# A change to a kernel

A Trainium2 kernel in raw Bass. Each change is traced through the code before it is run; then its result is given, and at the end why.

## The inputs

The reference program's inputs, by name, type and shape:

~~~text
x: float32 [8, 256, 128]
ctx_1024: float32 [8, 512, 128]
mask_Bx1x1xS2_ff0: float32 [8, 1, 1, 512]
L0_xattn_W_qkv: float32 [128, 384]
L0_xattn_W_self_out: float32 [128, 128]
L0_xattn_W_q: float32 [128, 128]
L0_xattn_W_kv: float32 [128, 256]
L0_xattn_W_cross_out: float32 [128, 128]
L0_xattn_W1: float32 [128, 512]
L0_xattn_b1: float32 [512]
L0_xattn_W2: float32 [512, 128]
L0_xattn_b2: float32 [128]
L0_xattn_ln1_scale: float32 [128]
L0_xattn_ln1_bias: float32 [128]
L0_xattn_ln2_scale: float32 [128]
L0_xattn_ln2_bias: float32 [128]
L0_xattn_ln3_scale: float32 [128]
L0_xattn_ln3_bias: float32 [128]
L1_xattn_Wq: float32 [128, 128]
L1_xattn_bq: float32 [128]
L1_xattn_Wk: float32 [128, 128]
L1_xattn_bk: float32 [128]
L1_xattn_Wv: float32 [128, 128]
L1_xattn_bv: float32 [128]
L1_xattn_Wf: float32 [128, 128]
L1_xattn_bf: float32 [128]
L1_xattn_ln_gamma: float32 [128]
L1_xattn_ln_beta: float32 [128]
L2_xattn_Wq: float32 [128, 128]
L2_xattn_Wk: float32 [128, 128]
L2_xattn_Wv: float32 [128, 128]
L2_xattn_Wo: float32 [128, 128]
L2_xattn_gamma: float32 [128]
L2_xattn_beta: float32 [128]
L3_xattn_trans_W: float32 [256, 128]
L3_xattn_trans_b: float32 [128]
~~~

## The kernel

This version passes the check below. Parts that the changes do not touch are left out, as marked.

~~~python
from contextlib import ExitStack
import numpy as np
import concourse.bass as bass
from concourse import mybir
from concourse.alu_op_type import AluOpType as ALU
B, LQ, LK, D = 8, 256, 512, 128
NH, DH = 16, 8
NPAIR, NQUAD = NH // 2, NH // 4
QT, KT = LQ // 128, LK // 128
F = 512
GROUPS = 8
HB = 64
R_MAX, R_MASK = 48, 51
NEG = -1.0e9
Q_PARTS = (0, 0, 0, 1, 1, 2)
K_PARTS = (0, 1, 2, 0, 1, 0)
N_PS, N_PST, N_PM = 3, 2, 3
# ... lines 18 to 24 stand in the diff
    ("NMT", "s"): (0.3, 0.3), ("NMT", "c"): (0.3, 0.3), ("NMT", "d"): (0.3, 0.3),
    ("PV", "s"): (0.3, 1.1), ("PV", "c"): (0.3, 1.1), ("PV", "d"): (0.3, 1.1),
# ... lines 27 to 40 stand in the diff
            put(k + 2, p, *[("ST", T, n, q, u) for u in range(ST_UNITS[T])])
# ... lines 42 to 65 stand in the diff
        k, T = 8 * B + 4 * m, TURN[m % 2]
        put(k - 7, 2, ("XS", T, m, 0, 0), ("CL", 0, m, 0, 0))
        put(k - 6, 2, ("XT", T, m, 0, 0), ("CT", 0, m, 0, 0), [("G1", T, m, u, 0) for u in range(3)])
        put(k - 5, 2, ("L1S", T, m, 0, 0), ("L1S", T, m, 1, 0), ("L1T", T, m, 0, 0), ("L1T", T, m, 1, 0), ("K", T, m, 0, 0))
# ... lines 70 to 78 stand in the diff
        put(k + 10, 2, ("L3T", T, m, 0, 0), ("L3T", T, m, 1, 0), ("L3A", T, m, 0, 0))
# ... lines 80 to 86 stand in the diff
    marks = [(lo + (hi - lo) * (k + 0.5) / len(groups), n, k, g)
             for n, ((lo, hi), groups) in enumerate(lanes) for k, g in enumerate(groups)]
    return [x for *_, g in sorted(marks, key=lambda m: m[:3]) for x in g]
MISC = {"NMT", "PV", "LNT", "QK", "K", "Q", "V", "OUTA", "OUTB", "OUTC", "CT", "FF1", "FF2", "WT", "XT", "G1", "L1S",
        "L1T", "L1A", "L1O", "YT", "CT3", "Y2T", "L3S", "L3T", "L3A", "L3H"}
class Counts:
    def __init__(self):
# ... lines 94 to 96 left out
        self.pt_used, self.mx_used = [0, 0], [0, 0]
        self.quads = {"s": 0, "c": 0, "d": 0}
        self.writes = {"s": 0, "k": 0, "q": 0}
        self.st_mark, self.done = {}, {}
        self.nT = {}
        self.last_load = {}
# ... lines 103 to 108 stand in the diff
        if T in ("s", "c", "d") and kind in ("S", "NM", "NMT", "ST", "PV", "QL", "KL", "QKL", "V", "OUTA", "OUTB", "OUTC"):
            if key not in self.nT:
                self.nT[key] = self.quads[T]
                self.quads[T] += 1
            r["t"] = self.nT[key]
        if kind == "PVC":
            r["bank"], r["pt"] = N_PM - 1, self.nT[(phase, "pt", T, n, q)]
        elif kind == "PV" and u:
            r["bank"] = N_PM - 1
        elif kind in MISC:
# ... lines 119 to 125 left out
            self.done[(phase, kind, T, n, q)] = (b, self.misc_used[b])
        if kind == "S":
            b = self.s % N_PS
            self.s += 1
# ... lines 130 to 142 stand in the diff
            r["bank"], r["free"] = b, self.st_used[b]
# ... lines 144 to 155 stand in the diff
            r["w"] = self.writes[w]
            self.writes[w] += 1
            self.nT[(phase, "w", w, T, n)] = r["w"]
        if kind in ("QKW", "QKL", "KW", "KL", "QW", "QL"):
            r["w"] = self.nT[(phase, "w", {"QK": "s", "K": "k", "Q": "q"}[kind[:-1]], T, n)]
# ... lines 161 to 177 stand in the diff
        kind, T, n, q, u = step
        p = phase
        if kind == "QK":
            return {"in": (p, "LNT", 0, n, 0)}
        if kind == "Q":
            return {"in": (p, "LNT", 1, n, 0)} if p == 1 else {"in": (p, "YT", T, n, 0)}
        if kind == "V":
            return {"in": (p, "LNT", 0, n, 0)} if T == "s" else {"in": (p, "CT", 0, n, 0)}
        if kind == "K":
            return {"in": (p, "CT", 0, n, 0)}
# ... lines 188 to 195 left out
        if kind == "LNS":
            src = {1: (1, "OUTC", "s", n, 0), 2: (1, "OUTC", "c", n, 0), 3: (2, "L1O", TURN[n % 2], n, 0), 4: (2, "OUTC", TURN[n % 2], n, 0)}.get(T)
# ... lines 198 to 261 left out
def program(nc, a, out):
# ... lines 263 to 266 left out
    with ExitStack() as ctx:
        def sb(name, shape, dt=f32):
            return ctx.enter_context(nc.sbuf_tensor(name, shape, dt))
        def sem(name):
            return ctx.enter_context(nc.semaphore(name))
# ... lines 272 to 276 left out
        half = sb("half", [128, 2])
# ... lines 278 to 289 left out
        bv4 = sb("bv4", [1, KT, D])
        bfb = sb("bfb", [128, D])
# ... lines 292 to 304 stand in the diff
        qone = first[0:16, LK // 2:LK // 2 + LQ // 2].bitcast(bf16)
        mx = [sb(f"mx{k}", [128, QT, 2, 2]) for k in range(2)]
# ... lines 307 to 310 left out
        width = {"s": 2 * LQ, "k": LK, "q": LQ}
        full32 = {w: sb(f"f32_{w}", [128, width[w]]) for w in "skq"}
        rest32 = {w: sb(f"r32_{w}", [128, width[w]]) for w in "skq"}
        split = {w: sb(f"split_{w}", [128, 3, width[w]], bf16) for w in "skq"}
# ... lines 315 to 321 stand in the diff
        zt = [sb(f"zt{w}", [128, QT, D]) for w in range(5)]
        nxT = [sb(f"nxT{w}", [128, LQ]) for w in range(3)]
        hT = sb("hT", [128, F // 128, LQ])
        cin, cin3 = sb("cin", [128, KT, D]), sb("cin3", [128, KT, D])
        ctxT = {T: sb(f"ctxT_{T}", [128, LK]) for T in "cd"}
        ctxT3 = sb("ctxT3", [128, LK])
        xl1, xb1, xo1 = (sb(n, [128, QT, D]) for n in ("xl1", "xb1", "xo1"))
        xT1, q1T, k1T, v1 = sb("xT1", [128, LQ]), sb("q1T", [128, LQ]), sb("k1T", [128, LK]), sb("v1", [128, KT, D])
        nm1, rs1, rr1 = sb("nm1", [128, QT]), sb("rs1", [128, QT]), sb("rr1", [128, QT])
        P1, P1T, attT = sb("P1", [128, QT, LK]), sb("P1T", [128, KT, LQ]), sb("attT", [128, LQ])
        y1 = {T: sb(f"y1_{T}", [128, QT, D]) for T in "cd"}
        yT1 = sb("yT1", [128, LQ])
        y1b = {T: sb(f"y1b_{T}", [128, QT, D]) for T in "cd"}
# ... lines 335 to 341 left out
        PS, PST, PM = ([ctx.enter_context(nc.psum_tensor(f"{name}{k}", [128, 512], f32)) for k in range(n)]
                       for name, n in (("PS", N_PS), ("PST", N_PST), ("PM", N_PM)))
        scr = {w: nc.dram_tensor(f"scr_{w}", [GROUPS, 128, n], bf16).ap() for w, n in (("sq", LQ), ("sk", LQ), ("q", LQ), ("k", LK))}
        mscr = nc.dram_tensor("mscr", [B, 3, LK], bf16).ap()
        xs = nc.dram_tensor("xs", [B, 128, QT, D], f32).ap()
        s_full, s_free = [sem(f"s_full{k}") for k in range(N_PS)], [sem(f"s_free{k}") for k in range(N_PS)]
        st_full, st_free = [sem(f"st_full{k}") for k in range(N_PST)], [sem(f"st_free{k}") for k in range(N_PST)]
        m_full, m_free = [sem(f"m_full{k}") for k in range(N_PM)], [sem(f"m_free{k}") for k in range(N_PM)]
        pv_done = [sem(f"pv_done{k}") for k in range(2)]
# ... lines 351 to 358 stand in the diff
        rstd_ok = [sem(f"rstd_ok{w}") for w in range(5)]
        z_ok = [sem(f"z_ok{w}") for w in range(5)]
        y_ok = {3: sem("y_ok3"), 4: sem("y_ok4")}
        x_in, xr_in, c_in, xs_in, c3_in = sem("x_in"), sem("xr_in"), sem("c_in"), sem("xs_in"), sem("c3_in")
        x1b_ok, xb_ok, y1b_ok = sem("x1b_ok"), sem("xb_ok"), {T: sem(f"y1b_ok_{T}") for T in "cd"}
        xs_out = sem("xs_out")
        nm1_ok, nm3_ok = sem("nm1_ok"), sem("nm3_ok")
        rr3_ok, p3_ok = sem("rr3_ok"), sem("p3_ok")
        th_ok, ob_ok, out_ok = sem("th_ok"), sem("ob_ok"), sem("out_ok")
        mask_in = sem("mask_in")
        w_in = [sem(f"w_in{k}") for k in range(3)]
        mask_split, zero_c, wqk_c = sem("mask_split"), sem("zero_c"), sem("wqk_c")
        id_ok, setup_v, setup_p, scr_const, mscr_ok = (sem(n) for n in ("id_ok", "setup_v", "setup_p", "scr_const", "mscr_ok"))
        chains = {e: sem(f"chain_{e}") for e in ("dve", "pool", "act")}
        class Chain:
            def __init__(self, eng, name):
                self.eng, self.sem, self.at = eng, chains[name], 0
            def __call__(self, ins):
                self.at += 1
                ins.then_inc(self.sem, 1)
                self.eng.wait_ge(self.sem, self.at)
            def restart(self):
                if self.at:
                    self.eng.sem_clear(self.sem)
                self.at = 0
        passed = sem("passed")
        def apart(eng):
            eng.sem_inc(passed, 1)
        def walk(eng, table, chain=None):
            for times, steps in parts:
                mine = [x for x in steps if x[0][0] in table]
                if not mine:
                    continue
                if chain:
                    chain.restart()
                if times == 1:
                    for s, r, phase in mine:
                        table[s[0]](s, {x: v[0] for x, v in r.items()}, phase)
                    continue
                with eng.Fori(0, times) as i:
                    for s, r, phase in mine:
                        table[s[0]](s, {x: v[0] if v[1] == 0 else i * v[1] + v[0] for x, v in r.items()}, phase)
                    if chain:
                        chain.restart()
        loads = ([], [], [])
        def load(dst, src, group=1):
# ... lines 405 to 417 left out
        for kt in range(KT):
# ... lines 419 to 435 left out
        def _(sp):
            for dst, src in loads[0]:
                sp.dma_start(dst, src).then_inc(w_in[0], 16)
            def step_ld(s, r, p):
                if s[3] == 0:
                    sp.wait_ge(setup_p, 1)
                    for name, src, n in (("sq", qone, LQ), ("sk", kone, LQ), ("q", qone, LQ), ("k", kone, LK)):
                        for j in range(2):
                            dst = scr[name].rearrange("g (j i p) n -> j g i p n", j=2, p=8)[j, 6:8]
                            sp.dma_start(dst, src[:, 0:n].rearrange("r (o n) -> r o n", o=1).to_broadcast([16, NPAIR, n])).then_inc(scr_const, 16)
                    return
                for group, (dst, src) in later[per_step * (s[3] - 1):per_step * s[3]]:
                    sp.dma_start(dst, src, allow_slow_non_contiguous=dst.shape[0] == 128 and dst.shape[-1] == F // 128).then_inc(w_in[group], 16)
            def step_wb(s, r, p):
                sp.wait_ge(zero_c, 4)
            def step_wt(s, r, p):
                sp.wait_ge(mask_split, 1)
                sp.dma_start(mscr, mkp).then_inc(mscr_ok, 16)
            def put(w, name, src, groups, lo=0):
                g, k = groups[0], len(groups)
                sp.dma_start(scr[name][g:g + k].rearrange("g r n -> r g n"), src).then_inc(scr_in[w], 16)
# ... lines 457 to 459 left out
                put(w, name, split[w][:, 2:3, off:off + n], (5,))
            def put_k(w, name, n, off=0):
# ... lines 462 to 484 stand in the diff
                sp.dma_start(xln[:, :, :], x_dram[r["n"]]).then_inc(x_in, 16)
            def step_xr(s, r, p):
                sp.wait_ge(m_free[r["prev_b"]], r["prev"])
                apart(sp)
                sp.dma_start(xr[:, :, :], x_dram[r["n"]]).then_inc(xr_in, 16)
            def step_cl(s, r, p):
                sp.wait_ge(m_free[r["prev_b"]], r["prev"])
                apart(sp)
# ... lines 493 to 503 left out
            def step_qkw(s, r, p):
                scratch_free("s", r)
                put_q("s", "sq", LQ)
                put_k("s", "sk", LQ, off=LQ)
            def step_qkl(s, r, p):
# ... lines 509 to 511 left out
                apart(sp)
                sp.wait_ge(st_free[0], r["e0"])
# ... lines 514 to 521 stand in the diff
                if p == 2:
                    if s[2] == 0:
                        sp.wait_ge(mscr_ok, 16)
                    for j in range(2):
                        dst = scr["k"].rearrange("g (j i p) n -> g j i p n", j=2, p=8)[6, j, 3:6]
                        sp.dma_start(dst, mscr[r["n"]].rearrange("t (o n) -> t o n", o=1).to_broadcast([3, 8, LK])).then_inc(mask_in, 16)
            def step_kl(s, r, p):
                sp.wait_ge(scr_in["k"], (r["w"] + 1) * 48)
                apart(sp)
                if p == 2:
                    sp.wait_ge(mask_in, (r["n"] + 1) * 32)
                    apart(sp)
                sp.wait_ge(st_free[0], r["e0"])
# ... lines 535 to 541 stand in the diff
            def step_ql(s, r, p):
                sp.wait_ge(scr_in["q"], (r["w"] + 1) * 48)
                apart(sp)
                sp.wait_ge(st_free[0], r["e0"])
# ... lines 546 to 558 stand in the diff
                apart(sp)
                sp.dma_start(xs[r["n"]], x3[:, :, :]).then_inc(xs_out, 16)
            def step_l3h(s, r, p):
                sp.wait_ge(ob_ok, r["n"] + 1)
                apart(sp)
                sp.dma_start(o_dram[r["n"]], ob[:, :, :]).then_inc(out_ok, 16)
            walk(sp, {"LD": step_ld, "WB": step_wb, "WT": step_wt, "XLN": step_xln, "XR": step_xr, "CL": step_cl, "CL3": step_cl3, "XS": step_xs, "QKW": step_qkw,
                      "QKL": step_qkl, "KW": step_kw, "KL": step_kl, "QW": step_qw, "QL": step_ql, "NMT": step_nmt,
# ... lines 567 to 569 left out
        def _(pool):
            chain = Chain(pool, "pool")
# ... lines 572 to 576 left out
            pool.memset(half[:, :], -0.5).then_inc(id_ok, 1)
# ... lines 578 to 590 left out
            pool.memset(QA["c"][:, :, :, :], 0.0).then_inc(zero_c, 1)
# ... lines 592 to 594 left out
            def step_wt(s, r, p):
                pool.wait_ge(w_in[2], n_w[2])
            def parts_of(w, r):
                chain(pool.tensor_tensor(rest32[w][:, :], full32[w][:, :], split[w][:, 0, :], ALU.subtract))
                chain(pool.tensor_copy(split[w][:, 1, :], rest32[w][:, :]))
                pool.tensor_tensor(split[w][:, 2, :], rest32[w][:, :], split[w][:, 1, :], ALU.subtract).then_inc(split_done[w], 1)
            def step_split(s, r, p):
                w = {"QK": "s", "K": "k", "Q": "q"}[s[0]]
                pool.wait_ge(m_free[r["bank"]], r["free"] + 1)
                apart(pool)
                parts_of(w, r)
# ... lines 606 to 612 stand in the diff
                pool.affine_select(out=d, in_=d, compare_op=ALU.is_ge, fill=0.0, base=0,
                                   pattern=[[0, 2], [1, 128]], channel_multiplier=-1).then_inc(causal_cut, 1)
            def step_lns(s, r, p):
                w = s[1]
                pool.wait_ge(stats[w], r["n"] + 1)
                apart(pool)
                chain(pool.tensor_scalar(ve[w][:, :], mv[w][:, :, 1], 1e-6 if w < 3 else 1e-5, None, ALU.add))
                pool.tensor_tensor(rstd[w][:, :], ve[w][:, :], half[:, :], ALU.pow).then_inc(rstd_ok[w], 1)
# ... lines 621 to 657 left out
            walk(pool, {"WT": step_wt, "QK": step_split, "K": step_split, "Q": step_split, "ST": step_st, "LNS": step_lns,
                        "X1B": step_x1b, "Y1B": step_y1b, "XS": step_xs, "LNG": step_lng, "L3H": step_l3h}, chain)
        @block.scalar
        def _(act):
            act.wait_ge(w_in[0], n_w[0])
            act.wait_ge(setup_v, 1)
            def step_wb(s, r, p):
                act.wait_ge(w_in[1], n_w[1])
                act.wait_ge(zero_c, 4)
# ... lines 667 to 673 stand in the diff
                n = 256 if T == "s" and u % 2 else 512
                act.activation(PT[par][:, u // 2, u % 2, 0:n], PST[r["bank"]][:, 0:n], ACT.Exp).then_inc(st_free[r["bank"]], 1)
            def step_lnt(s, r, p):
# ... lines 677 to 680 left out
            def step_split(s, r, p):
                w = {"QK": "s", "K": "k", "Q": "q"}[s[0]]
# ... lines 683 to 685 left out
                per = 96 if w == "s" else 48
# ... lines 687 to 692 stand in the diff
                T = s[1]
                n = KTS[T] * D
                act.activation(V1[T][:, 0:KTS[T], :, 0:DH], bank[:, 0:n].rearrange("k (t h d) -> k t h d", h=NH, d=DH), ACT.Copy).then_inc(free, 1)
            def step_outb(s, r, p):
                act.wait_ge(m_full[r["bank"]], r["full"])
                act.activation(cnT[:, :], PM[r["bank"]][:, 0:LQ], ACT.Copy).then_inc(m_free[r["bank"]], 1)
            def step_ct3(s, r, p):
                act.wait_ge(m_full[r["bank"]], r["full"])
                act.activation(ctxT3[:, :], PM[r["bank"]][:, 0:LK], ACT.Copy).then_inc(m_free[r["bank"]], 1)
            def step_xt(s, r, p):
                act.wait_ge(m_full[r["bank"]], r["full"])
                act.activation(xT1[:, :], PM[r["bank"]][:, 0:LQ], ACT.Copy).then_inc(m_free[r["bank"]], 1)
            def step_yt(s, r, p):
                act.wait_ge(m_full[r["bank"]], r["full"])
                act.activation(yT1[:, :], PM[r["bank"]][:, 0:LQ], ACT.Copy).then_inc(m_free[r["bank"]], 1)
            def step_y2t(s, r, p):
                act.wait_ge(m_full[r["bank"]], r["full"])
                act.activation(y2T[:, :], PM[r["bank"]][:, 0:LQ], ACT.Copy).then_inc(m_free[r["bank"]], 1)
            def step_l1a(s, r, p):
                act.wait_ge(m_full[r["bank"]], r["full"])
                act.activation(attT[:, :], PM[r["bank"]][:, 0:LQ], ACT.Copy).then_inc(m_free[r["bank"]], 1)
            def step_l3a(s, r, p):
                act.wait_ge(m_full[r["bank"]], r["full"])
                act.activation(tiT[:, :], PM[r["bank"]][:, 0:LQ], ACT.Copy).then_inc(m_free[r["bank"]], 1)
            def step_ct(s, r, p):
                dst = ctxT["c" if p == 1 else TURN[s[2] % 2]]
                act.wait_ge(m_full[r["bank"]], r["full"])
                act.activation(dst[:, :], PM[r["bank"]][:, :], ACT.Copy).then_inc(m_free[r["bank"]], 1)
# ... lines 721 to 736 left out
            def step_l1s(s, r, p):
                act.wait_ge(m_full[r["bank"]], r["full"])
                bank, free = PM[r["bank"]], m_free[r["bank"]]
                qt = s[3]
                act.wait_ge(nm1_ok, r["n"] * QT + qt + 1)
                act.activation(P1[:, qt, :], bank[:, :], ACT.Exp, bias=nm1[:, qt:qt + 1], accum_out=rs1[:, qt:qt + 1]).then_inc(free, 1)
            def step_l3s(s, r, p):
# ... lines 744 to 746 left out
                qt = s[3]
                act.activation(P3[:, qt, :], bank[:, :], ACT.Exp, bias=nm3[:, qt:qt + 1], accum_out=rs3[:, qt:qt + 1]).then_inc(free, 1)
            def step_l3n(s, r, p):
                act.wait_ge(rr3_ok, r["n"] + 1)
                for qt in range(QT):
                    ins = act.activation(P3[:, qt, :], P3[:, qt, :], ACT.Copy, scale=rr3[:, qt:qt + 1])
                ins.then_inc(p3_ok, 1)
# ... lines 754 to 760 stand in the diff
        @block.vector
        def _(dve):
            chain = Chain(dve, "dve")
            chain(dve.memset(V1["d"][:, :, :, :], 0.0))
            chain(dve.memset(V1["d"][:, :, :, DH:DH + 1], 1.0))
            chain(dve.memset(QA["d"][:, :, :, :], 0.0))
            chain(dve.memset(ones1[:, :], 1.0))
            dve.wait_ge(w_in[0], n_w[0])
            scale = float(np.float32(1.0) / np.sqrt(np.float32(DH)))
            def permuted(dst, src, by):
# ... lines 771 to 776 left out
            def step_wb(s, r, p):
# ... lines 778 to 781 left out
            def step_wt(s, r, p):
                dve.wait_ge(w_in[2], n_w[2])
                chain(dve.tensor_scalar(mk, mk, NEG, None, ALU.mult))
                chain(dve.tensor_copy(mkp[:, 0, :], mk))
                chain(dve.tensor_tensor(mkr, mk, mkp[:, 0, :], ALU.subtract))
                chain(dve.tensor_copy(mkp[:, 1, :], mkr))
# ... lines 788 to 791 left out
                permuted(wkp[2], bank[:, 128:256], 1.0)
# ... lines 793 to 799 stand in the diff
                dve.wait_ge(s_full[r["bank"]], r["free"] + 1)
                if T == "s":
                    dve.sem_inc(passed, 1)
                    pp, j = u // 2, u % 2
                    dve.tensor_tensor_reduce(out=junk[:, r["bank"], 0:128], in0=bank[:, 0:128], in1=causal[:, 128:256], scale=1.0, scalar=-3.0e38,
                                             op0=ALU.add, op1=ALU.max, accum_out=mx[par][:, 0, j, pp:pp + 1])
                    dve.tensor_tensor_reduce(out=junk[:, r["bank"], 128:384], in0=bank[:, 128:384], in1=causal[:, :], scale=1.0, scalar=-3.0e38,
                                             op0=ALU.add, op1=ALU.max, accum_out=mx[par][:, 1, j, pp:pp + 1]).then_inc(free, 1)
                else:
# ... lines 809 to 815 stand in the diff
                dve.sem_inc(passed, 1)
                chain(dve.tensor_scalar(nms[par][:, :, :, 0, :], mx[par][:, :, :, :], -1.0, None, ALU.mult))
                chain(dve.scalar_tensor_tensor(nr[par][:, :, :, :], mx[par][:, :, :, :], -1.0, nms[par][:, :, :, 0, :], ALU.mult, ALU.subtract))
                chain(dve.tensor_copy(nms[par][:, :, :, 1, :], nr[par][:, :, :, :]))
                dve.tensor_tensor(nms[par][:, :, :, 2, :], nr[par][:, :, :, :], nms[par][:, :, :, 1, :],
                                  ALU.subtract).then_inc(nm_split[par], 1)
# ... lines 822 to 833 stand in the diff
                if w == 0:
                    dve.wait_ge(x_in, 16 * (r["n"] + 1))
# ... lines 836 to 844 stand in the diff
                src = {0: xln, 1: x1, 2: x2, 3: xo1, 4: xo2}[w]
# ... lines 846 to 848 left out
                for t in range(QT):
                    ins = dve.tensor_scalar(zt[w][:, t, :], src[:, t, :], mv[w][:, t, 0:1], rstd[w][:, t:t + 1], ALU.subtract, ALU.mult)
                ins.then_inc(z_ok[w], 1)
            def step_outa(s, r, p):
# ... lines 853 to 882 left out
            def step_l1t(s, r, p):
                dve.wait_ge(m_full[r["bank"]], r["full"])
                bank, free = PM[r["bank"]], m_free[r["bank"]]
                qt = s[3]
                dve.tensor_copy(P1T[:, :, qt * 128:qt * 128 + 128], bank[:, :].rearrange("k (t q) -> k t q", t=KT)).then_inc(free, 1)
# ... lines 888 to 908 left out
            def step_l3h(s, r, p):
                dve.wait_ge(m_full[r["bank"]], r["full"])
                bank, free = PM[r["bank"]], m_free[r["bank"]]
# ... lines 912 to 918 stand in the diff
        def _(pe):
# ... lines 920 to 922 left out
            def transposed(bank, blocks):
                for k, src in enumerate(blocks):
                    ins = pe.transpose(bank[:, 128 * k:128 * k + 128], src, ident[:, :])
                return ins
            def mm(out_, l, m, first=True, last=True):
                return pe.matmul(out_, l, m, start=first, stop=True, skip_group_check=True)
            def step_wb(s, r, p):
# ... lines 930 to 932 left out
            def step_wt(s, r, p):
                pe.wait_ge(w_in[2], n_w[2])
                pe.wait_ge(m_free[r["bank"]], r["free"])
# ... lines 936 to 956 stand in the diff
                o = bank[0:12, 0:128].bitcast(bf16)
                for qt in range(QT):
# ... lines 959 to 980 stand in the diff
                    if T == "s":
# ... lines 982 to 986 left out
                for c in range(4):
                    pp, j = c // 2, c % 2
                    lhs = V1[T][:, kt, 4 * q + c, :]
                    if T == "s" and kt == 1:
# ... lines 991 to 996 left out
                if kt == KTS[T] - 1:
                    ins.then_inc(pv_done[par], 1)
            def step_lnt(s, r, p):
# ... lines 1000 to 1003 left out
            def step_qk(s, r, p):
# ... lines 1005 to 1007 left out
                bank, fullsem = PM[r["bank"]], m_full[r["bank"]]
                mm(bank[:, 0:LQ], wqp["s"][:, :], nxT[0][:, :])
                mm(bank[:, LQ:2 * LQ], wkp["s"][:, :], nxT[0][:, :]).then_inc(fullsem, 1)
            def step_q(s, r, p):
# ... lines 1012 to 1014 left out
                bank, fullsem = PM[r["bank"]], m_full[r["bank"]]
                mm(bank[:, 0:LQ], wqp[p][:, :], (nxT[1] if p == 1 else yT1)[:, :]).then_inc(fullsem, 1)
            def step_k(s, r, p):
# ... lines 1018 to 1020 left out
                bank, fullsem = PM[r["bank"]], m_full[r["bank"]]
                mm(bank[:, :], wkp[p][:, :], ctxT[s[1]][:, :]).then_inc(fullsem, 1)
            def step_v(s, r, p):
# ... lines 1024 to 1026 left out
                bank, fullsem = PM[r["bank"]], m_full[r["bank"]]
                T = s[1]
                src = nxT[0] if T == "s" else ctxT[T]
# ... lines 1030 to 1033 left out
            def step_outa(s, r, p):
                if r["in_b"] != r["bank"]:
                    pe.wait_ge(m_free[r["in_b"]], r["in"])
                qt = s[3]
                pe.wait_ge(m_free[r["bank"]], r["free"])
                transposed(PM[r["bank"]], [CT[s[1]][:, g, 128 * qt:128 * qt + 128] for g in range(NQUAD)]).then_inc(m_full[r["bank"]], 1)
# ... lines 1040 to 1048 left out
                bank, fullsem = PM[r["bank"]], m_full[r["bank"]]
# ... lines 1050 to 1061 left out
                bank, fullsem = PM[r["bank"]], m_full[r["bank"]]
# ... lines 1063 to 1070 left out
                bank, fullsem = PM[r["bank"]], m_full[r["bank"]]
# ... lines 1072 to 1087 left out
                bank, fullsem = PM[r["bank"]], m_full[r["bank"]]
# ... lines 1089 to 1098 left out
            def step_l1s(s, r, p):
# ... lines 1100 to 1102 left out
                bank, fullsem = PM[r["bank"]], m_full[r["bank"]]
                mm(bank[:, :], q1T[:, 128 * s[3]:128 * s[3] + 128], k1T[:, :]).then_inc(fullsem, 1)
# ... lines 1105 to 1113 left out
                bank, fullsem = PM[r["bank"]], m_full[r["bank"]]
# ... lines 1115 to 1121 left out
                bank, fullsem = PM[r["bank"]], m_full[r["bank"]]
# ... lines 1123 to 1137 left out
            def step_l3s(s, r, p):
# ... lines 1139 to 1143 left out
                bank, fullsem = PM[r["bank"]], m_full[r["bank"]]
                mm(bank[:, :], y2T[:, 128 * s[3]:128 * s[3] + 128], ctxT3[:, :]).then_inc(fullsem, 1)
# ... lines 1146 to 1153 left out
                bank, fullsem = PM[r["bank"]], m_full[r["bank"]]
# ... lines 1155 to 1161 left out
                bank, fullsem = PM[r["bank"]], m_full[r["bank"]]
# ... lines 1163 to 1191 left out
~~~

## The check

Each version is built for the chip and then run in the instruction-level simulator with its race detector on. The run must end, and the outputs must be finite and agree with the reference within bounds. A version can fail by a data race, a semaphore race, a deadlock, NaN or inf, wrong values, a read of memory that it has not written, or a refusal by the build. The simulator fills memory that was never written with NaN and refuses most reads of bytes that still belong to an earlier tile. The race detector takes semaphore waits and drains, with what follows from them, as order. Queue order serves between TensorE's matmuls and transposes, except in the row-tile case below; on another engine it does not order a compute instruction's write after an earlier compute instruction's read, whatever the distance. It also counts as data races, when nothing orders them, two engines on one PSUM bank and 32-partition quadrant, reads included; two matmuls from different row tiles of one tiling mode into one bank and quadrant; and two Pool instructions in which different Q7 cores both read or both write the same 16 partitions, the cores being counted from each operand's start partition. A wait on an engine's compute instruction covers its earlier compute instructions. Most reads of SBUF or PSUM bytes last written under another tensor's name are refused, padding included.

## Change 1, to the kernel above

~~~diff
--- before.py
+++ after.py
@@ -18,7 +18,7 @@
 S_USES = {"s": 4, "c": 8, "d": 8}
 ST_UNITS = {"s": 4, "c": 8, "d": 8}
 KTS = {"s": 2, "c": 4, "d": 4}
-LATER_LOADS = (-12, -9, -8, -7, -5, -3, 1, 2)
+LATER_LOADS = (-19, -17, -15, -13, -9, -7, -5, -3)
 TURN = "dc"
 SPAN = {
     ("NM", "s"): (1.0, 1.0), ("NM", "c"): (1.0, 1.0), ("NM", "d"): (1.0, 1.0),
@@ -27,14 +27,16 @@
     ("PVC", "s"): (0.1, 0.1), ("PVC", "c"): (0.1, 0.1), ("PVC", "d"): (0.1, 0.1),
     ("OUTA", "s"): (0.15, 1.0), ("OUTA", "c"): (0.15, 1.0), ("OUTA", "d"): (0.15, 1.0),
 }
+def parity(p, T, q):
+    return q % 2 if p == 2 else int(T == "c")
 def all_slots():
     slots = {}
     def put(slot, p, *steps):
         first = steps[0]
         slots.setdefault(slot, []).append((SPAN.get(first[:2], (0.0, 1.0)), [[(x, p) for x in (g if isinstance(g, list) else [g])] for g in steps]))
-    def attention(base, p, T, n):
+    def attention(base, step, p, T, n):
         for q in range(NQUAD):
-            k = base + q
+            k = base + step * q
             put(k, p, *[("S", T, n, q, u) for u in range(S_USES[T])])
             put(k, p, ("NM", T, n, q, 0))
             put(k + 1, p, ("NMT", T, n, q, 0))
@@ -42,24 +44,29 @@
             put(k + 3, p, *[("PV", T, n, q, u) for u in range(KTS[T])])
             put(k + 4, p, ("PVC", T, n, q, 0))
     for n in range(B):
-        s, c = 8 * n - 8, 8 * n
-        put(s - 7, 1, ("XLN", 0, n, 0, 0))
-        put(s - 5, 1, ("LNS", 0, n, 0, 0))
-        put(s - 4, 1, ("LNZ", 0, n, 0, 0), ("LNT", 0, n, 0, 0), ("QK", "s", n, 0, 0), ("QKW", "s", n, 0, 0))
+        s, c = 8 * n - 14, 8 * n + 1
+        put(s - 8, 1, ("XLN", 0, n, 0, 0))
+        put(s - 6, 1, ("LNS", 0, n, 0, 0))
+        put(s - 5, 1, ("LNZ", 0, n, 0, 0), ("LNT", 0, n, 0, 0), ("QK", "s", n, 0, 0))
+        put(s - 4, 1, ("QKW", "s", n, 0, 0))
         put(s - 2, 1, ("QKL", "s", n, 0, 0))
-        put(s - 1, 1, ("V", "s", n, 0, 0))
-        attention(s, 1, "s", n)
-        put(s + 1, 1, ("XR", 0, n, 0, 0))
-        put(s + 4, 1, ("CL", 0, n, 0, 0))
-        put(s + 7, 1, ("OUTA", "s", n, 0, 0), ("OUTA", "s", n, 1, 0), ("OUTB", "s", n, 0, 0), ("OUTC", "s", n, 0, 0))
-        put(c, 1, ("LNS", 1, n, 0, 0), ("LNZ", 1, n, 0, 0))
-        put(c, 1, ("CT", 0, n, 0, 0), ("K", "c", n, 0, 0))
-        put(c + 1, 1, ("LNT", 1, n, 0, 0), ("KW", "c", n, 0, 0), ("Q", "c", n, 0, 0), ("QW", "c", n, 0, 0))
-        put(c + 2, 1, ("KL", "c", n, 0, 0))
-        put(c + 3, 1, ("QL", "c", n, 0, 0), ("V", "c", n, 0, 0))
-        put(c + 4, 1, ("X1B", 0, n, 0, 0))
-        attention(c + 4, 1, "c", n)
-        put(c + 11, 1, ("OUTA", "c", n, 0, 0), ("OUTA", "c", n, 1, 0), ("OUTB", "c", n, 0, 0), ("OUTC", "c", n, 0, 0))
+        put(s + 2, 1, ("QKL", "s", n, 1, 0))
+        put(s + 2, 1, ("V", "s", n, 0, 0))
+        attention(s, 2, 1, "s", n)
+        put(s + 5, 1, ("XR", 0, n, 0, 0))
+        put(s + 10, 1, ("OUTA", "s", n, 0, 0), ("OUTA", "s", n, 1, 0), ("OUTB", "s", n, 0, 0), ("OUTC", "s", n, 0, 0))
+        put(c - 7, 1, ("CL", 0, n, 0, 0))
+        put(c - 5, 1, ("CT", 0, n, 0, 0), ("K", "c", n, 0, 0))
+        put(c - 4, 1, ("KW", "c", n, 0, 0))
+        put(c - 4, 1, ("LNS", 1, n, 0, 0), ("LNZ", 1, n, 0, 0), ("LNT", 1, n, 0, 0))
+        put(c - 3, 1, ("Q", "c", n, 0, 0), ("QW", "c", n, 0, 0))
+        put(c - 2, 1, ("KL", "c", n, 0, 0))
+        put(c - 1, 1, ("QL", "c", n, 0, 0))
+        put(c + 2, 1, ("KL", "c", n, 1, 0), ("QL", "c", n, 1, 0))
+        put(c + 2, 1, ("V", "c", n, 0, 0))
+        attention(c, 2, 1, "c", n)
+        put(c + 3, 1, ("X1B", 0, n, 0, 0))
+        put(c + 10, 1, ("OUTA", "c", n, 0, 0), ("OUTA", "c", n, 1, 0), ("OUTB", "c", n, 0, 0), ("OUTC", "c", n, 0, 0))
         put(c + 12, 1, ("LNS", 2, n, 0, 0), ("LNZ", 2, n, 0, 0), ("LNT", 2, n, 0, 0))
         put(c + 13, 1, ("FF1", 0, n, 0, 0), ("FF1", 0, n, 1, 0), ("FF2", 0, n, 0, 0))
     for m in range(B):
@@ -70,9 +77,10 @@
         put(k - 4, 2, ("L1A", T, m, 0, 0), ("KW", T, m, 0, 0), ("L1O", T, m, 0, 0), ("LNS", 3, m, 0, 0), ("LNZ", 3, m, 0, 0), ("LNG", 3, m, 0, 0))
         put(k - 3, 2, ("YT", T, m, 0, 0), ("Q", T, m, 0, 0), ("QW", T, m, 0, 0))
         put(k - 2, 2, ("KL", T, m, 0, 0), ("QL", T, m, 0, 0))
+        put(k - 1, 2, ("KL", T, m, 1, 0), ("QL", T, m, 1, 0))
         put(k - 1, 2, ("V", T, m, 0, 0))
         put(k, 2, ("Y1B", T, m, 0, 0))
-        attention(k, 2, T, m)
+        attention(k, 1, 2, T, m)
         put(k + 7, 2, ("OUTA", T, m, 0, 0), ("OUTA", T, m, 1, 0), ("OUTB", T, m, 0, 0), ("OUTC", T, m, 0, 0))
         put(k + 8, 2, ("LNS", 4, m, 0, 0), ("CL3", T, m, 0, 0), ("LNZ", 4, m, 0, 0), ("LNG", 4, m, 0, 0))
         put(k + 9, 2, ("CT3", T, m, 0, 0), ("Y2T", T, m, 0, 0), ("L3S", T, m, 0, 0), ("L3S", T, m, 1, 0), ("L3N", T, m, 0, 0))
@@ -80,7 +88,7 @@
         put(k + 11, 2, ("L3H", T, m, 0, 0))
     for g, slot in enumerate(LATER_LOADS):
         put(slot, 1, ("LD", 0, 0, g, 0))
-    put(-2, 1, ("WB", 0, 0, 0, 0))
+    put(-6, 1, ("WB", 0, 0, 0, 0))
     put(4, 1, ("WT", 0, 0, 0, 0))
     return slots
 def in_order(lanes):
@@ -103,6 +111,7 @@
     def resolve(self, step, phase):
         kind, T, n, q, u = step
         r = {"n": n}
+        par = parity(phase, T, q)
         if phase == 2:
             r["j"] = n // 2
         key = (phase, T, n)
@@ -130,13 +139,13 @@
             r["bank"], r["free"] = b, self.s_used[b]
             self.s_used[b] += 1
             if u == 0:
-                r["mx"] = self.mx_used[q % 2]
+                r["mx"] = self.mx_used[par]
         if kind == "NM":
             r["s0"], r["s1"], r["s2"] = self.s_used
         if kind == "NMT":
-            r["mx"] = self.mx_used[q % 2]
-            self.mx_used[q % 2] += 1
-            self.done[(phase, "MX", T, n, q)] = (q % 2, self.mx_used[q % 2])
+            r["mx"] = self.mx_used[par]
+            self.mx_used[par] += 1
+            self.done[(phase, "MX", T, n, q)] = (par, self.mx_used[par])
         if kind == "ST":
             b = self.st % N_PST
             self.st += 1
@@ -144,12 +153,12 @@
             self.st_used[b] += 1
             r["mx"] = self.done[(phase, "MX", T, n, q)][1]
             if u == 0:
-                r["pt"] = self.pt_used[q % 2]
+                r["pt"] = self.pt_used[par]
             if u == ST_UNITS[T] - 1:
                 self.done[(phase, "EXP", T, n, q)] = tuple(self.st_used)
         if kind == "PV" and not u:
-            self.pt_used[q % 2] += 1
-            r["pt"] = self.nT[(phase, "pt", T, n, q)] = self.pt_used[q % 2]
+            self.pt_used[par] += 1
+            r["pt"] = self.nT[(phase, "pt", T, n, q)] = self.pt_used[par]
             r["st0"], r["st1"] = self.done[(phase, "EXP", T, n, q)]
         if kind in ("QK", "K", "Q"):
             w = {"QK": "s", "K": "k", "Q": "q"}[kind]
@@ -161,17 +170,18 @@
         if kind in ("QKW", "KW", "QW"):
             r["ldT_b"], r["ld"] = self.last_load.get(kind[:-1], (0, 0))
         if kind in ("QKL", "KL", "QL"):
-            self.last_load[kind[:-1]] = ("scd".index(T), 32 * (r["t"] + 1))
-            before = self.last_exp(T)
+            if q == 1:
+                self.last_load[kind[:-1]] = ("scd".index(T), 32 * (r["t"] + 1))
+            before = self.last_exp(T, q)
             r["e0"], r["e1"] = before
         ins = self.inputs(step, phase)
         for name, src in ins.items():
             r[name + "_b"], r[name] = self.done.get(src, (0, 0))
         return r
-    def last_exp(self, T):
+    def last_exp(self, T, half):
         best = (0,) * N_PST
         for k, v in self.done.items():
-            if k[1] == "EXP" and (k[2] == "c") == (T == "c"):
+            if k[1] == "EXP" and k[4] // 2 == half and (k[2] == "c") == (T == "c"):
                 best = max(best, v)
         return best
     def inputs(self, step, phase):
@@ -292,13 +302,13 @@
         gb = {3: (sb("g3", [128, D]), sb("be3", [128, D])), 4: (sb("g4", [128, D]), sb("be4", [128, D]))}
         tw = sb("tw", [128, 2, D])
         tbb = sb("tbb", [128, D])
-        QA = {T: sb(f"QA_{T}", [128, NPAIR, 2, LQ], bf16) for T in "cd"}
+        QA = {T: sb(f"QA_{T}", [128, 2, NPAIR, LQ], bf16) for T in "cd"}
         KA = {T: sb(f"KA_{T}", [128, NPAIR, LK], bf16) for T in "cd"}
         V1 = {T: sb(f"V1_{T}", [128, KT, NH, 32]) for T in "cd"}
         CT = {T: sb(f"CT_{T}", [128, NQUAD, LQ]) for T in "cd"}
         for of in (QA, KA, V1, CT):
             of["s"] = of["d"]
-        nk = {"s": LQ, "c": LK, "d": LK}
+        KA["s"] = KA["d"][:, 0:NPAIR // 2, :].rearrange("k (a b) n -> k a (b n)", a=1).rearrange("k a (p n) -> k (a p) n", n=LQ)
         PT = [sb(f"PT{k}", [128, 4, 2, 512]) for k in range(2)]
         first = PT[0][:, :, :, :].rearrange("k a b n -> k (a b n)")
         kone = first[0:16, 0:LK // 2].bitcast(bf16)
@@ -315,7 +325,7 @@
         rr = sb("rr", [128, QT, NQUAD, 4])
         cn, cnT = sb("cn", [128, QT, D]), sb("cnT", [128, LQ])
         xln, xr, x1, x1b, x2, x3 = (sb(n, [128, QT, D]) for n in ("xln", "xr", "x1", "x1b", "x2", "x3"))
-        bst = sb("bst", [128, QT, 6])
+        bst = [sb(f"bst{w}", [128, QT, 6]) for w in range(5)]
         mv = [sb(f"mv{w}", [128, QT, 2]) for w in range(5)]
         ve = [sb(f"ve{w}", [128, QT]) for w in range(5)]
         rstd = [sb(f"rstd{w}", [128, QT]) for w in range(5)]
@@ -351,8 +361,8 @@
         nm_split = [sem(f"nm_split{k}") for k in range(2)]
         nm_in = [sem(f"nm_in{k}") for k in range(2)]
         causal_cut = sem("causal_cut")
-        q_in = {T: sem(f"q_in_{T}") for T in "scd"}
-        k_in = {T: sem(f"k_in_{T}") for T in "scd"}
+        q_in = {(T, h): sem(f"q_in_{T}{h}") for T in "scd" for h in range(2)}
+        k_in = {(T, h): sem(f"k_in_{T}{h}") for T in "scd" for h in range(2)}
         split_done = {w: sem(f"split_done_{w}") for w in "skq"}
         scr_in = {w: sem(f"scr_in_{w}") for w in "skq"}
         stats = [sem(f"stats{w}") for w in range(5)]
@@ -462,23 +472,26 @@
                 put(w, name, split[w][:, 0:3, off:off + n], (0, 1, 2))
                 put(w, name, split[w][:, 0:2, off:off + n], (3, 4))
                 put(w, name, split[w][:, 0:1, off:off + n], (5,))
-            def get_q(T, name, w):
+            def get_q(T, name, half):
+                pairs = slice(NPAIR // 2 * half, NPAIR // 2 * (half + 1))
                 for j in range(2):
-                    sp.dma_start(QA[T][HB * j:HB * j + HB, :, j, :],
-                                 scr[name].rearrange("g (j i p) n -> j g i p n", j=2, p=8)[j]).then_inc(q_in[T], 16)
-            def get_k(T, name, w):
+                    sp.dma_start(QA[T][HB * j:HB * j + HB, j, pairs, :],
+                                 scr[name].rearrange("g (j i p) n -> j g i p n", j=2, p=8)[j, :, :, pairs]).then_inc(q_in[T, half], 16)
+            def get_k(T, name, half):
+                pairs = slice(NPAIR // 2 * half, NPAIR // 2 * (half + 1))
                 for j in range(2):
-                    sp.dma_start(KA[T][HB * j:HB * j + HB, :, 0:nk[T]],
-                                 scr[name].rearrange("g (j i p) n -> j g i p n", j=2, p=8)[j]).then_inc(k_in[T], 16)
+                    sp.dma_start(KA[T][HB * j:HB * j + HB, pairs, :],
+                                 scr[name].rearrange("g (j i p) n -> j g i p n", j=2, p=8)[j, :, :, pairs]).then_inc(k_in[T, half], 16)
             def scratch_free(w, r):
                 sp.wait_ge(split_done[w], r["w"] + 1)
                 apart(sp)
                 T = "scd"[r["ldT_b"]]
-                sp.wait_ge((q_in if w == "q" else k_in)[T], r["ld"])
-                apart(sp)
-                if w == "s":
-                    sp.wait_ge(q_in[T], r["ld"])
+                for half in range(2):
+                    sp.wait_ge((q_in if w == "q" else k_in)[T, half], r["ld"])
                     apart(sp)
+                    if w == "s":
+                        sp.wait_ge(q_in[T, half], r["ld"])
+                        apart(sp)
             def step_xln(s, r, p):
                 sp.wait_ge(z_ok[0], r["n"])
                 apart(sp)
@@ -514,8 +527,8 @@
                 apart(sp)
                 sp.wait_ge(st_free[1], r["e1"])
                 apart(sp)
-                get_q("s", "sq", "s")
-                get_k("s", "sk", "s")
+                get_q("s", "sq", s[3])
+                get_k("s", "sk", s[3])
             def step_kw(s, r, p):
                 scratch_free("k", r)
                 put_k("k", "k", LK)
@@ -535,7 +548,7 @@
                 apart(sp)
                 sp.wait_ge(st_free[1], r["e1"])
                 apart(sp)
-                get_k(s[1], "k", "k")
+                get_k(s[1], "k", s[3])
             def step_qw(s, r, p):
                 scratch_free("q", r)
                 put_q("q", "q", LQ)
@@ -546,13 +559,13 @@
                 apart(sp)
                 sp.wait_ge(st_free[1], r["e1"])
                 apart(sp)
-                get_q(s[1], "q", "q")
+                get_q(s[1], "q", s[3])
             def step_nmt(s, r, p):
-                T, q, par = s[1], s[3], s[3] % 2
+                T, q, par = s[1], s[3], parity(p, s[1], s[3])
                 sp.wait_ge(m_free[r["bank"]], r["free"] + 1)
                 apart(sp)
                 for j in range(2):
-                    sp.dma_start(QA[T][HB * j + R_MAX:HB * j + R_MAX + 3, 2 * q:2 * q + 2, j, :],
+                    sp.dma_start(QA[T][HB * j + R_MAX:HB * j + R_MAX + 3, j, 2 * q:2 * q + 2, :],
                                  nmt[par][6 * j:6 * j + 6, :]).then_inc(nm_in[par], 16)
             def step_ff2(s, r, p):
                 sp.wait_ge(m_free[r["bank"]], r["free"] + 1)
@@ -606,7 +619,7 @@
             def step_st(s, r, p):
                 if s[1] != "s":
                     return
-                par, u = s[3] % 2, s[4]
+                par, u = parity(p, s[1], s[3]), s[4]
                 pool.wait_ge(st_free[r["bank"]], r["free"] + 1)
                 apart(pool)
                 d = PT[par][:, u // 2, u % 2, 0:256 if u % 2 else 512].rearrange("k (j n) -> k j n", j=2)[:, :, 0:128]
@@ -667,7 +680,7 @@
             def step_wt(s, r, p):
                 act.wait_ge(w_in[2], n_w[2])
             def step_st(s, r, p):
-                T, q, u, par = s[1], s[3], s[4], s[3] % 2
+                T, q, u, par = s[1], s[3], s[4], parity(p, s[1], s[3])
                 act.wait_ge(st_full[r["bank"]], r["free"] + 1)
                 if u == 0:
                     act.wait_ge(pv_done[par], r["pt"])
@@ -687,6 +700,9 @@
                 act.wait_ge(scr_in[w], r["w"] * per)
                 act.activation(full32[w][:, :], bank[:, 0:width[w]], ACT.Copy)
                 act.activation(split[w][:, 0, :], bank[:, 0:width[w]], ACT.Copy).then_inc(free, 1)
+            def step_pvc(s, r, p):
+                act.wait_ge(pv_done[parity(p, s[1], s[3])], r["pt"])
+                act.activation(CT[s[1]][:, s[3], :], PM[r["bank"]][:, 0:LQ], ACT.Copy).then_inc(m_free[r["bank"]], 1)
             def step_v(s, r, p):
                 act.wait_ge(m_full[r["bank"]], r["full"])
                 bank, free = PM[r["bank"]], m_free[r["bank"]]
@@ -754,7 +770,7 @@
             def step_l3h(s, r, p):
                 act.wait_ge(m_free[r["bank"]], r["free"] + 1)
                 act.activation(hb[:, :, :], hb[:, :, :], ACT.Tanh).then_inc(th_ok, 1)
-            walk(act, {"WB": step_wb, "WT": step_wt, "ST": step_st, "LNT": step_lnt, "QK": step_split, "K": step_split, "Q": step_split, "V": step_v,
+            walk(act, {"WB": step_wb, "WT": step_wt, "ST": step_st, "LNT": step_lnt, "QK": step_split, "K": step_split, "Q": step_split, "V": step_v, "PVC": step_pvc,
                        "OUTB": step_outb, "CT": step_ct, "CT3": step_ct3, "XT": step_xt,
                        "YT": step_yt, "Y2T": step_y2t, "L1A": step_l1a, "L3A": step_l3a,
                        "FF1": step_ff1, "G1": step_g1, "L1S": step_l1s, "L3S": step_l3s, "L3N": step_l3n, "L3H": step_l3h})
@@ -793,7 +809,7 @@
                 chain(dve.tensor_copy(wv2[:, :], bank[:, 256:384]))
                 dve.tensor_copy(wo2[:, :], bank[:, 384:512]).then_inc(free, 1)
             def step_s(s, r, p):
-                T, q, u, par = s[1], s[3], s[4], s[3] % 2
+                T, q, u, par = s[1], s[3], s[4], parity(p, s[1], s[3])
                 bank, free = PS[r["bank"]], s_free[r["bank"]]
                 if u == 0:
                     dve.wait_ge(nm_split[par], r["mx"])
@@ -809,7 +825,7 @@
                     pp, j, qt = u // 4, u // 2 % 2, u % 2
                     dve.reduce_max(mx[par][:, qt, j, pp:pp + 1], bank[:, :], X).then_inc(free, 1)
             def step_nm(s, r, p):
-                par = s[3] % 2
+                par = parity(p, s[1], s[3])
                 dve.wait_ge(s_free[0], r["s0"])
                 dve.wait_ge(s_free[1], r["s1"])
                 dve.wait_ge(s_free[2], r["s2"])
@@ -822,12 +838,9 @@
             def step_nmt(s, r, p):
                 dve.wait_ge(m_full[r["bank"]], r["full"])
                 bank, free = PM[r["bank"]], m_free[r["bank"]]
-                par = s[3] % 2
+                par = parity(p, s[1], s[3])
                 dve.wait_ge(nm_in[par], 32 * r["mx"])
                 dve.tensor_copy(nmt[par][:, :], bank[0:12, 0:128].bitcast(bf16)).then_inc(free, 1)
-            def step_pvc(s, r, p):
-                dve.wait_ge(pv_done[s[3] % 2], r["pt"])
-                dve.tensor_copy(CT[s[1]][:, s[3], :], PM[r["bank"]][:, 0:LQ]).then_inc(m_free[r["bank"]], 1)
             def step_lns(s, r, p):
                 w = s[1]
                 src = {0: xln, 1: x1, 2: x2, 3: xo1, 4: xo2}[w]
@@ -836,9 +849,9 @@
                 else:
                     dve.wait_ge(m_free[r["in_b"]], r["in"])
                 for t in range(QT):
-                    chain(dve.bn_stats(bst[:, t, :], src[:, t, :]))
+                    chain(dve.bn_stats(bst[w][:, t, :], src[:, t, :]))
                 for t in range(QT):
-                    ins = dve.bn_aggr(mv[w][:, t, :], bst[:, t, :])
+                    ins = dve.bn_aggr(mv[w][:, t, :], bst[w][:, t, :])
                 ins.then_inc(stats[w], 1)
             def step_lnz(s, r, p):
                 w = s[1]
@@ -912,7 +925,7 @@
                 dve.wait_ge(ob_ok, r["n"])
                 dve.tensor_tensor(hb[:, :, :], bank[:, 0:LQ].rearrange("q (t d) -> q t d", t=QT),
                                   tbb[:, :].rearrange("p (o n) -> p o n", o=1).to_broadcast([128, QT, D]), ALU.add).then_inc(free, 1)
-            walk(dve, {"WB": step_wb, "WT": step_wt, "S": step_s, "NM": step_nm, "NMT": step_nmt, "PVC": step_pvc, "LNS": step_lns, "LNZ": step_lnz, "OUTA": step_outa,
+            walk(dve, {"WB": step_wb, "WT": step_wt, "S": step_s, "NM": step_nm, "NMT": step_nmt, "LNS": step_lns, "LNZ": step_lnz, "OUTA": step_outa,
                        "OUTC": step_outc, "FF2": step_ff2, "L1S": step_l1s, "L1T": step_l1t, "L1O": step_l1o, "L3S": step_l3s,
                        "L3N": step_l3n, "L3T": step_l3t, "L3H": step_l3h}, chain)
         @block.tensor
@@ -936,21 +949,21 @@
                 transposed(PM[r["bank"]], [w2raw[:, k, :] for k in range(4)]).then_inc(m_full[r["bank"]], 1)
             def step_s(s, r, p):
                 T, q, u = s[1], s[3], s[4]
-                if q == 0 and u == 0:
-                    pe.wait_ge(q_in[T], 32 * (r["t"] + 1))
-                    pe.wait_ge(k_in[T], 32 * (r["t"] + 1))
+                if q % 2 == 0 and u == 0:
+                    pe.wait_ge(q_in[T, q // 2], 32 * (r["t"] + 1))
+                    pe.wait_ge(k_in[T, q // 2], 32 * (r["t"] + 1))
                 pe.wait_ge(s_free[r["bank"]], r["free"])
                 bank = PS[r["bank"]]
                 if T == "s":
                     pr, j = 2 * q + u // 2, u % 2
-                    mm(bank[:, 0:128], QA[T][:, pr, j, 0:128], KA[T][:, pr, 0:128])
-                    ins = mm(bank[:, 128:384], QA[T][:, pr, j, 128:256], KA[T][:, pr, 0:LQ])
+                    mm(bank[:, 0:128], QA[T][:, j, pr, 0:128], KA[T][:, pr, 0:128])
+                    ins = mm(bank[:, 128:384], QA[T][:, j, pr, 128:256], KA[T][:, pr, 0:LQ])
                 else:
                     pr, j, qt = 2 * q + u // 4, u // 2 % 2, u % 2
-                    ins = mm(bank[:, :], QA[T][:, pr, j, 128 * qt:128 * qt + 128], KA[T][:, pr, :])
+                    ins = mm(bank[:, :], QA[T][:, j, pr, 128 * qt:128 * qt + 128], KA[T][:, pr, :])
                 ins.then_inc(s_full[r["bank"]], 1)
             def step_nmt(s, r, p):
-                par = s[3] % 2
+                par = parity(p, s[1], s[3])
                 pe.wait_ge(nm_split[par], r["mx"] + 1)
                 pe.wait_ge(m_free[r["bank"]], r["free"])
                 bank, fullsem = PM[r["bank"]], m_full[r["bank"]]
@@ -959,22 +972,22 @@
                     ins = pe.transpose(o[:, 128 * qt:128 * qt + 128], nms[par][:, qt, :, :, :].rearrange("q j t p -> q (j t p)"), identb[:, :])
                 ins.then_inc(fullsem, 1)
             def step_st(s, r, p):
-                T, q, u, par = s[1], s[3], s[4], s[3] % 2
+                T, q, u, par = s[1], s[3], s[4], parity(p, s[1], s[3])
                 pe.wait_ge(nm_in[par], 32 * r["mx"])
                 pe.wait_ge(st_free[r["bank"]], r["free"])
                 bank = PST[r["bank"]]
                 if T == "s":
                     pr = 2 * q + u // 2
                     if u % 2 == 0:
-                        ins = mm(bank[:, :], KA[T][:, pr, 0:128], QA[T][:, pr, :, :].rearrange("k j n -> k (j n)"))
+                        ins = mm(bank[:, :].rearrange("k (j n) -> k j n", j=2), KA[T][:, pr, 0:128], QA[T][:, :, pr, :])
                     else:
-                        ins = mm(bank[:, 0:256].rearrange("k (j n) -> k j n", j=2), KA[T][:, pr, 128:256], QA[T][:, pr, :, 128:256])
+                        ins = mm(bank[:, 0:256].rearrange("k (j n) -> k j n", j=2), KA[T][:, pr, 128:256], QA[T][:, :, pr, 128:256])
                 else:
                     pr, kt = 2 * q + u // 4, u % 4
-                    ins = mm(bank[:, :], KA[T][:, pr, 128 * kt:128 * kt + 128], QA[T][:, pr, :, :].rearrange("k j n -> k (j n)"))
+                    ins = mm(bank[:, :].rearrange("k (j n) -> k j n", j=2), KA[T][:, pr, 128 * kt:128 * kt + 128], QA[T][:, :, pr, :])
                 ins.then_inc(st_full[r["bank"]], 1)
             def step_pv(s, r, p):
-                T, q, kt, par = s[1], s[3], s[4], s[3] % 2
+                T, q, kt, par = s[1], s[3], s[4], parity(p, s[1], s[3])
                 if kt == 0:
                     pe.wait_ge(st_free[0], r["st0"])
                     pe.wait_ge(st_free[1], r["st1"])
~~~

### Trace

1. The diff, hunk by hunk.
 - `LATER_LOADS` moves to slots -19 to -3.
 - `parity` is added: `q % 2` in phase 2, 0 for "s" and 1 for "c" in phase 1. It indexes `mx`, `nms`, `nmt`, `PT`, `nm_split`, `nm_in`, `pv_done`.
 - The slot plan: `attention` gains `step`; s = 8n-14, c = 8n+1, both with step 2; `QKL`, `KL`, `QL` run in two halves; `WB` goes to -6.
 - `resolve`: counters by parity; `last_load` set only at half 1; `last_exp` by half.
 - `QA` becomes [128, 2, NPAIR, LQ]; `KA["s"]` becomes a packed view of `KA["d"]` pairs 0-3.
 - `bst` per w; `q_in`, `k_in` per (T, half).
 - SP: `get_q`, `get_k`, `scratch_free`, the NMT write.
 - `step_pvc` moves from vector to scalar.
 - PE: half waits and new `QA` operands.

2. Loads and WB. Before, WB at -2 had groups 0-5 (last at -3) ahead of it and 6, 7 (slots 1, 2) behind. Now groups 0-5 end at -7, WB is at -6, and 6, 7 are at -5, -3, ahead of WT at 4. The bytes ahead of each are at least those ahead before. Group 0 at -19 precedes the first QKL at -16. K "c" for n=0 is at -4 and OUTA "s" at -4, both after WB.

3. Shapes. `KA["d"][:, 0:4, :]` is 4*512 = 2048 contiguous elements, regrouped as 8*256. `QA[T][64j:64j+64, j, pairs, :]` is [64, 4, 256] against a source [8, 8, 4, 256]; in each the last two dims are contiguous, so the source reduces to 8, 8, 1024 and the destination to 64, 1024. For K "c" they reduce to 8, 8, 2048 and 64, 2048. `QA[T][:, :, pr, :]` is [128, 2, 256] into `bank[:, :].rearrange("k (j n) -> k j n", j=2)`: 512 fp32, one bank. Later dims step inside a partition, as the Trainium skill's SBUF page demands. NMT writes [3, 2, 256] from six rows in (t p) order, matching `"q (j t p)"`. `bst` grows by four tiles of 48 bytes; six semaphores are added.

4. Half counts. For (1, s, n) both QKL steps share the key (phase, T, n), so one `t`. Each half issues two DMAs, 32 on its own semaphore. PE waits 32*(t+1) at q=0 on half 0 and q=2 on half 1. For s the second load is at s+2 and S q=2 at s+4; for c, c+2 and c+4; in phase 2, k-1 and k+2. Each load precedes its reader.

5. Scratch reuse. QKW n is at s-4; half 1 of n-1 is at s-6. KW for c n+1 is at c+4, half 1 of n at c+2. At the border, half 1 of c 7 is at 59, KW of m=0 at 60, QW at 61. `last_load` thus names the previous half 1 each time, and `scratch_free` waits for both halves. The first trip has ld = 0.

6. Does a half load overwrite operands in use? s n+1 half 0 is at 8n-8 and waits for exps of quads 0, 1 of n (ST at 8n-12, 8n-10); quads 2, 3 use pairs 4-7, untouched. Half 1 is at 8n-4; ST q=3 is at 8n-6. c half 0 is at c-2, with quad 1's ST of n-1 at c-4; half 1 is at c+2, that q=3 ST at c.

7. The packed view: all of `KA["s"]` lies in the half 0 pairs of `KA["d"]`. The first d half 0 load (slot 62) waits only for s exps of quads 0, 1. Are quads 2, 3 of s n=7 covered? Their last ST is at 50. KL waits `scr_in["k"]`, whose DMA followed `split_done`, Pool's wait on ACT's `m_free`, and ACT's wait on the K matmul at 59. PE's wait chain covers its earlier instructions, so ST at 50 is done. Closed by `sp.wait_ge(scr_in["k"], ...)`.

8. Parity. s quads all use 0. S of q+1 at k+2 waits `nm_split[par]` after NMT at k+1 raised the count. NM of q+1 overwrites `nms` after the DVE NMT at k+1 waited on PE's transpose. ST of q+1 is at k+4, PV of q at k+3, so `pv_done[par]` guards `PT`. Border: c 7 q=3 has S 63, NMT 64, ST 65, PV 66 on parity 1; d q=1 has S 65, NMT 66, ST 67. In order.

9. PVC on ACT. ScalarE may read PSUM; it writes `CT` in SBUF. It waits `pv_done` with its own `pt` and releases `m_free` once, as DVE did. OUTA s is at s+10 with mark at least 0.15, PVC q=3 at s+10 with mark 0.1. The next PVC into `CT` waits a PV that PE issues after OUTA (PV 8n-3 against OUTA 8n-4; for c, c+11 against c+10). The DVE waits removed with it guarded only this copy, except any transitive use, taken up in step 11.

10. Other moved reads. V "s" reads `nxT[0]` at 8n-12; LNT of n+1 is at 8n-11. V writes `V1["s"]` at 8n-12 after PV q=3 of n-1 at 8n-13. `ctxT["c"]` is read by V at 8n+3 and rewritten by CT at 8n+4. XR at 8n-9 follows OUTC of n-1 at 8n-12. XLN at s-8 follows LNZ of n-1 at s-13. Shared `bst` would have lost its LNS-to-LNZ separation; five tiles answer that.

11. X1B is now at c+3 = 8n+4, the slot of OUTC "s" n+1. Does DVE overwrite `x1` while Pool reads it? In that slot X1B has mark 0.5 and OUTC 0.15+0.85*3.5/4 = 0.894, so list order holds. The engine order rests on OUTC's own wait, which is left out. Earlier an indirect chain existed as well (causal_cut of a later ST, PV, DVE PVC); now ST q=3 is at 8n+2, before X1B, so that chain is gone. `x1b_ok` exists, and the visible reuse cases carry direct waits (`dve.wait_ge(ob_ok, r["n"])`). Open, possible only; any such wait on X1B n would be met, as it precedes OUTC.

12. Weighing. Waits point back in the list, so no cycle shows. Values: same products, an fp32 copy moved to ACT. The riskiest visible access is the d load over the packed `KA["s"]`, closed in step 7; the residual doubt is `x1` in step 11, a data race if unguarded. The forecast is a pass.

Verdict before the run: it passes the check (chance of passing: 69 in 100).

### Result

The version passed the check.

## Why change 1 passed

A near version failed with a semaphore race:

~~~text
SemaphoreRace: PE (I-11486) waits for semaphore $125 q_in_d >= 32, which can be met by SP (I-953) (incremented it to 16), SP (I-954) (incremented it to 32) and also by SP (I-974) (incremented it to 48), SP (I-975) (incremented it to 64): on hardware the wait may pass after either.
~~~

From that version to this one:

~~~diff
--- before.py
+++ after.py
@@ -172,5 +172,5 @@
         if kind in ("QKL", "KL", "QL"):
             if q == 1:
-                self.last_load[kind[:-1]] = ("scd".index(T), 64 * (r["t"] + 1))
+                self.last_load[kind[:-1]] = ("scd".index(T), 32 * (r["t"] + 1))
             before = self.last_exp(T, q)
             r["e0"], r["e1"] = before
@@ -362,6 +362,6 @@
         nm_in = [sem(f"nm_in{k}") for k in range(2)]
         causal_cut = sem("causal_cut")
-        q_in = {T: sem(f"q_in_{T}") for T in "scd"}
-        k_in = {T: sem(f"k_in_{T}") for T in "scd"}
+        q_in = {(T, h): sem(f"q_in_{T}{h}") for T in "scd" for h in range(2)}
+        k_in = {(T, h): sem(f"k_in_{T}{h}") for T in "scd" for h in range(2)}
         split_done = {w: sem(f"split_done_{w}") for w in "skq"}
         scr_in = {w: sem(f"scr_in_{w}") for w in "skq"}
@@ -477,19 +477,20 @@
                 for j in range(2):
                     sp.dma_start(QA[T][HB * j:HB * j + HB, j, pairs, :],
-                                 scr[name].rearrange("g (j i p) n -> j g i p n", j=2, p=8)[j, :, :, pairs]).then_inc(q_in[T], 16)
+                                 scr[name].rearrange("g (j i p) n -> j g i p n", j=2, p=8)[j, :, :, pairs]).then_inc(q_in[T, half], 16)
             def get_k(T, name, half):
                 pairs = slice(NPAIR // 2 * half, NPAIR // 2 * (half + 1))
                 for j in range(2):
                     sp.dma_start(KA[T][HB * j:HB * j + HB, pairs, :],
-                                 scr[name].rearrange("g (j i p) n -> j g i p n", j=2, p=8)[j, :, :, pairs]).then_inc(k_in[T], 16)
+                                 scr[name].rearrange("g (j i p) n -> j g i p n", j=2, p=8)[j, :, :, pairs]).then_inc(k_in[T, half], 16)
             def scratch_free(w, r):
                 sp.wait_ge(split_done[w], r["w"] + 1)
                 apart(sp)
                 T = "scd"[r["ldT_b"]]
-                sp.wait_ge((q_in if w == "q" else k_in)[T], r["ld"])
-                apart(sp)
-                if w == "s":
-                    sp.wait_ge(q_in[T], r["ld"])
+                for half in range(2):
+                    sp.wait_ge((q_in if w == "q" else k_in)[T, half], r["ld"])
                     apart(sp)
+                    if w == "s":
+                        sp.wait_ge(q_in[T, half], r["ld"])
+                        apart(sp)
             def step_xln(s, r, p):
                 sp.wait_ge(z_ok[0], r["n"])
@@ -950,6 +951,6 @@
                 T, q, u = s[1], s[3], s[4]
                 if q % 2 == 0 and u == 0:
-                    pe.wait_ge(q_in[T], 64 * r["t"] + 16 * (q + 2))
-                    pe.wait_ge(k_in[T], 64 * r["t"] + 16 * (q + 2))
+                    pe.wait_ge(q_in[T, q // 2], 32 * (r["t"] + 1))
+                    pe.wait_ge(k_in[T, q // 2], 32 * (r["t"] + 1))
                 pe.wait_ge(s_free[r["bank"]], r["free"])
                 bank = PS[r["bank"]]
~~~

The easiest place to break is the split load. In phase 2 `QL` half 0 stands at k-2, half 1 at k-1, and the first `S` at k, so half 1 can be in flight before PE passes its wait for half 0.

In the near version both halves incremented one `q_in[T]`, and PE waited for `64 * r["t"] + 16 * (q + 2)`: 32 at t=0, q=0. The message says SP I-953 and I-954 bring it to 32, and I-974 and I-975 to 64. These are likely the two halves. Increments from the later pair can fill the count, so 32 does not prove that half 0 landed.

Here `q_in[T, half]` and `k_in[T, half]` give each half its own count, and PE waits `q_in[T, q // 2]` for `32 * (r["t"] + 1)`. The next increment of that semaphore is the same half of a later load. That load first waits on `st_free[0]` and `st_free[1]` for `last_exp(T, q)`, the exps of that half's quads. Those follow PE's wait.

The deciding rule is in the message. The Trainium skill's DMA page agrees: two DMAs in flight on one semaphore let a wait pass early, one semaphore per in-flight slot. So the near version's fault is a hazard on a chip too (not run there).

The trace in hindsight. The forecast was right. Steps 4 and 6 decided it: 32 per half on its own semaphore, and each reload after its own quads' exps. The trace used step 6 only for operand reuse and never asked whether a later increment could meet PE's wait. It ranked the packed `KA["s"]` as riskiest instead.

The slots rechecked (62 against 50, 59 before 60 and 61, 8n+4 for both X1B and OUTC) and the mark 0.894 hold.

Step 7 relied on ACT's left-out wait for the K matmul. Step 11's earlier indirect chain was a guess through left-out lines. Its open doubt over `x1` is settled for the simulator: no race was reported; the guarding line is not printed.

To carry over. When one load is split into parts that can be in flight together and are waited for separately, check that each part has its own semaphore, and that the next increment of each is ordered after the wait on the current one or after the increments which that wait counts.
